# A change to a kernel

A Trainium2 kernel in Tile for eight cores. Each change is traced through the code before it is run; then its result is given, and at the end why.

## The inputs

From the reference program:

~~~python
kernel_name = 'mk_macaron_d2_jaxref_r8_182807'
~~~

The reference program's inputs, by name, type and shape, before any split over the cores:

~~~text
L0_attn_x: bfloat16 [8, 512, 128]
L0_attn_w_in: bfloat16 [128, 512]
L0_attn_conv_w: bfloat16 [256, 1, 4]
L0_attn_conv_b: bfloat16 [256]
L0_attn_w_B: bfloat16 [256, 16]
L0_attn_w_C: bfloat16 [16, 256]
L0_attn_w_out: bfloat16 [256, 128]
L0_ffn_W1: bfloat16 [8, 128, 512]
L0_ffn_b1: bfloat16 [8, 512]
L0_ffn_W2: bfloat16 [8, 512, 128]
L0_ffn_b2: bfloat16 [8, 128]
L0_ffn_gate_W: bfloat16 [128, 8]
L0_ffn_shared_W: bfloat16 [128, 128]
L0_ffn_shared_b: bfloat16 [128]
L0_ffn_gamma: bfloat16 [128]
L0_ffn_beta: bfloat16 [128]
L1_attn_w_attn: bfloat16 [128, 2056]
L1_attn_w_proj: bfloat16 [1024, 128]
L1_attn_ln_w: bfloat16 [64]
L1_ffn_router_w: bfloat16 [8, 128]
L1_ffn_w1: bfloat16 [8, 128, 512]
L1_ffn_b1: bfloat16 [8, 512]
L1_ffn_w2: bfloat16 [8, 512, 128]
L1_ffn_b2: bfloat16 [8, 128]
~~~

## The kernel

This version passes the check below. Parts that the changes do not touch are left out, as marked.

~~~python
import numpy as np
import ml_dtypes
import concourse.bass as bass
import concourse.tile as tile
from concourse import mybir
ACT = mybir.ActivationFunctionType
ALU = mybir.AluOpType
AX = mybir.AxisListType
DT = mybir.dt
BF = DT.bfloat16
FH = DT.float16
F32 = DT.float32
GROUP = [list(range(8))]
CAP = 768.0
BIAS = {
    "A50": -2, "A51": 10, "F10": 290, "F11": 289, "F30": 148, "F31": 220, "F40": 197, "F41": 207, "F60":
    244, "F61": 120, "G50": -53, "G51": 106, "H50": 41, "H51": -63, "P10": -11, "P11": -229, "P30":
    -175, "P31": -119, "P50": 166, "P51": -96, "S20": -133, "S21": 50, "X10": -28, "X11": -176, "X30":
    -25, "X31": -153, "X40": 114, "X41": -188, "X60": -167, "X61": 78, "out": -182, "w": -28, "warm":
    3000, "wl": -298,
}
HEAD_STEP = 1500
TABLE_PENALTY = 44000
def input_shard_spec():
    return {"L0_attn_x": (("core_a", "core_b", "hbm"), None, None)}
def _consts():
    i = np.arange(128)
    ident = np.eye(128)
    tri = (i[:, None] <= i[None, :]).astype(np.float64)
    low = (i[:, None] > i[None, :]).astype(np.float64)
    cen = ident - 1.0 / 128
    neg = np.where(i[:, None] > i[None, :], -1e30, 0.0)
    ones = np.ones((128, 128))
    dup = (i[:, None] % 64 == i[None, :] % 64).astype(np.float64)
    T = 512
    div = 2.0 * np.pi / float(T) ** (np.arange(0, 64, 2, dtype=np.float32) / 64)
    ang = np.arange(T, dtype=np.float32)[:, None] * np.asarray(div, dtype=np.float32)[None, :]
    cos = np.repeat(np.cos(ang), 2, axis=-1).T
    sin = np.repeat(np.sin(ang), 2, axis=-1).T
    tab = np.concatenate([cos, sin], 0)
    bmat = np.concatenate([ident, tri, low, neg, ones, cen, dup, ident / 128, ones / 128, tri - ident], 1).astype(ml_dtypes.bfloat16)
    hmat = np.concatenate([ident] + [tab], 1).astype(np.float16)
    pm = np.zeros((8, 8), np.float32)
    for r in range(8):
        pm[r, :r] = 1.0
    fmat = np.concatenate([ident, np.tile(np.arange(8), (128, 1))], 1).astype(np.float32)
    return bmat, hmat, pm, fmat
class Lazy:
    __slots__ = ("t", "chain", "shape", "count")
    def __init__(self, t, chain, shape, count):
        self.t, self.chain, self.shape, self.count = t, chain, shape, count
    def __getitem__(self, idx):
        shape, count = None, None
        if self.shape is not None:
            ix = idx if isinstance(idx, tuple) else (idx,)
            shape = []
            for d, i in enumerate(ix):
                if isinstance(i, slice):
                    a, b, st = i.indices(self.shape[d])
                    shape.append((b - a + st - 1) // st)
            shape += list(self.shape[len(ix):])
            count = int(np.prod(shape))
        return Lazy(self.t, self.chain + (("__getitem__", (idx,), {}),), shape, count)
    def rearrange(self, *a, **k):
        return Lazy(self.t, self.chain + (("rearrange", a, k),), None, self.count)
    def unsqueeze(self, d):
        sh = None if self.shape is None else list(self.shape[:d]) + [1] + list(self.shape[d:])
        return Lazy(self.t, self.chain + (("unsqueeze", (d,), {}),), sh, self.count)
    def to_broadcast(self, sh):
        return Lazy(self.t, self.chain + (("to_broadcast", (sh,), {}),), list(sh), int(np.prod(sh)))
    def real(self):
        x = self.t.get()
        for name, a, k in self.chain:
            x = getattr(x, name)(*a, **k)
        return x
class LTile(Lazy):
    __slots__ = ("pool", "dt", "name", "tag", "bufs", "obj", "left", "writers", "readers", "psum")
    def __init__(self, pool, shape, dt, name, tag, bufs, psum):
        super().__init__(self, (), list(shape), int(np.prod(shape)))
        self.pool, self.dt, self.name, self.tag, self.bufs, self.psum = pool, dt, name, tag, bufs, psum
        self.obj, self.left, self.writers, self.readers = None, 0, [], []
    def get(self):
        if self.obj is None:
            kw = {} if self.tag is None else {"tag": self.tag, "bufs": self.bufs}
            self.obj = self.pool.tile(self.shape, self.dt, name=self.name, **kw)
        return self.obj
class Op:
    __slots__ = ("eng", "fn", "cost", "deps", "succ", "tiles", "rank", "idx", "ndep", "ready", "extra", "table", "bias", "ph", "step")
def _res(v):
    return v.real() if isinstance(v, Lazy) else v
class Recorder:
    def __init__(self, tc):
        self.tc, self.ops, self.tiles = tc, [], []
        self.loads, self.bytes, self.ph, self.step = 0, 0, "w", 0
    def tile(self, pool, shape, dt, name, tag=None, bufs=None, psum=False):
        t = LTile(pool, shape, dt, name, tag, bufs, psum)
        self.tiles.append(t)
        return t
    def add(self, eng, cost, fn, reads, writes, extra=0.0, table=None):
        op = Op()
        op.table, op.ph, op.step = table, self.ph, self.step
        op.eng, op.cost, op.fn, op.extra = eng, cost, fn, extra
        op.idx, op.deps, op.succ = len(self.ops), {}, []
        rt = {r.t for r in reads}
        wt = {w.t for w in writes}
        for t in rt:
            for w in t.writers:
                op.deps[w] = True
        for t in wt:
            for w in t.writers:
                if w.eng == eng:
                    op.deps.setdefault(w, False)
            for r in t.readers:
                if r is not op:
                    op.deps.setdefault(r, r.eng != eng)
        for t in rt:
            t.readers.append(op)
        for t in wt:
            t.writers.append(op)
        op.tiles = list(rt | wt)
        for t in op.tiles:
            t.left += 1
        self.ops.append(op)
        return op
    def emit(self):
        ops = self.ops
        for op in ops:
            for d in op.deps:
                d.succ.append(op)
        def lat(a, b, true):
            if a.eng == b.eng:
                return (127.0 if true and a.eng != "P" else 0.0) + a.extra
            return (190.0 if true else 100.0) + a.extra
        for op in reversed(ops):
            op.bias = 1000.0 * BIAS.get(op.ph, 0) - HEAD_STEP * op.step
            op.rank = 0.01 + op.cost + max((s.rank + lat(op, s, s.deps[op]) for s in op.succ), default=0.0)
        engs = ("P", "A", "V", "G", "D")
        free = {e: 0.0 for e in engs}
        avail = {e: [] for e in engs}
        used = {}
        frees = []
        for op in ops:
            op.ndep, op.ready = len(op.deps), 0.0
            if op.ndep == 0:
                avail[op.eng].append(op)
        order = []
        t = 0.0
        have = set()
        table = None
        while len(order) < len(ops):
            for f in [f for f in frees if f[0] <= t]:
                used[f[1]] -= 1
                frees.remove(f)
            progress = False
            for e in engs:
                if free[e] > t:
                    continue
                best, top = None, 0.0
                for op in avail[e]:
                    sw = op.table is not None and op.table != table
                    val = op.rank + op.bias - 0.05 * op.idx - (TABLE_PENALTY if sw else 0.0)
                    if op.ready > t or (best is not None and val <= top):
                        continue
                    need = {}
                    for x in op.tiles:
                        if x.tag is not None and x not in have:
                            need[x.tag] = need.get(x.tag, 0) + 1
                    lim = {x.tag: x.bufs for x in op.tiles if x.tag is not None}
                    if all(used.get(k, 0) + n <= lim[k] for k, n in need.items()):
                        best, top = op, val
                if best is None:
                    continue
                op = best
                avail[e].remove(op)
                order.append(op)
                end = t + op.cost
                if op.table is not None and op.table != table:
                    end += 1283.0
                    table = op.table
                free[e] = end
                for x in op.tiles:
                    if x.tag is not None and x not in have:
                        have.add(x)
                        used[x.tag] = used.get(x.tag, 0) + 1
                    x.left -= 1
                    if x.left == 0 and x.tag is not None:
                        frees.append((end + 100.0, x.tag))
                for s in op.succ:
                    s.ndep -= 1
                    s.ready = max(s.ready, end + lat(op, s, s.deps[op]))
                    if s.ndep == 0:
                        avail[s.eng].append(s)
                progress = True
            if progress:
                continue
            nxt = [free[e] for e in engs if free[e] > t]
            nxt += [o.ready for e in engs for o in avail[e] if o.ready > t]
            nxt += [f[0] for f in frees if f[0] > t]
            if not nxt:
                raise RuntimeError("schedule stuck %s %s" % (used, [(o.eng, o.idx, [(x.name, x.tag) for x in o.tiles if x not in have]) for e in engs for o in avail[e]][:30]))
            t = min(nxt)
        self.span = max(free.values())
        with self.tc.manual_schedule():
            for op in order:
                op.fn()
class Eng:
    def __init__(self, rec, key, eng):
        self._r, self._k, self._e = rec, key, eng
    def __getattr__(self, m):
        def call(*a, cost=None, after=(), **k):
            out = k["out"] if "out" in k else a[0]
            ins = [v for v in list(a[1:]) + [v for n, v in k.items() if n != "out"] if isinstance(v, Lazy)]
            outs = [out] if isinstance(out, Lazy) else []
            r = self._r
            if cost is None:
                cost = self.estimate(m, out, ins, k)
            ins = ins + list(after)
            extra = 0.0
            if m == "dma_start":
                extra = 2000.0
                if outs:
                    r.loads += 1
                    r.bytes += out.count * 2
                    extra += max(0.0, r.bytes / 360.0 - 379.0 * r.loads)
            fn = getattr(self._e, m)
            def go():
                fn(*[_res(v) for v in a], **{n: _res(v) for n, v in k.items()})
            table = None
            if m == "activation":
                f = a[2]
                table = 1 if f in (ACT.Gelu, ACT.Tanh) else 2 if f == ACT.Exp else 3 if f == ACT.Ln else None
            return r.add(self._k, cost, go, ins, outs, extra, table)
        return call
    def estimate(self, m, out, ins, k):
        if self._k == "D":
            return 400.0
        n = 768 if out.count is None else out.count // out.t.shape[0]
        if out.shape is not None:
            n = out.count // out.shape[0]
        ps = out.t.psum or any(i.t.psum for i in ins)
        wide = out.t.dt in (F32,) or any(i.t.dt in (F32,) and i.count and i.count > 4096 for i in ins)
        e = self._k
        if e == "P":
            slow = any(i.t.dt == F32 for i in ins)
            return max(n, 40) * (1.3 if slow else 0.545) + 3.0
        if e == "A":
            return 55.0 + n * 0.83 + (95.0 if any(i.t.dt == F32 and i.t.shape[-1] < 4 for i in ins) else 0.0)
        if e == "V":
            if m in ("bn_stats",):
# ... lines 250 to 255 left out
            if m == "tensor_tensor_scan":
                return 70.0 + 2.1 * n
            if m in ("scalar_tensor_tensor", "tensor_scalar") and n == 128:
                return 263.0
            if ps or wide:
# ... lines 261 to 264 left out
        if e == "G":
            if m == "memset":
                return 30.0 + 0.8 * n
            if m == "tensor_tensor" and n <= 2:
                return 664.0
            return 110.0 + n * (3.0 if m == "tensor_scalar" and wide else 2.1 if wide else 1.75)
        return 400.0
def kernel(tc, ins, outs):
    nc = tc.nc
    out = outs[0]
    with (
# ... lines 276 to 278 left out
        tc.psum_pool(name="pa", bufs=2) as pa,
        tc.psum_pool(name="pb", bufs=2) as pb,
        tc.psum_pool(name="pc", bufs=2) as pc,
    ):
        rec = Recorder(tc)
        V, S, P, G, D = (Eng(rec, k, e) for k, e in (("V", nc.vector), ("A", nc.scalar), ("P", nc.tensor),
                                                   ("G", nc.gpsimd), ("D", nc.sync)))
        class Pool:
            def __init__(self, pool, bufs, psum=False):
                self.pool, self.bufs, self.psum = pool, bufs, psum
            def tile(self, shape, dt, name, tag=None, bufs=None):
                if tag is None and self.bufs > 1:
                    tag = name
                return rec.tile(self.pool, shape, dt, name, tag, bufs or self.bufs, self.psum)
        cp, wp, xp = Pool(cp, 1), Pool(wp, 2), Pool(xp, 2)
        pa, pb, pc = Pool(pa, 2, True), Pool(pb, 2, True), Pool(pc, 2, True)
        bmat_np, hmat_np, pm_np, fmat_np = _consts()
        bmat_d = nc.inline_tensor(bmat_np, name="c_bmat")
# ... lines 297 to 300 left out
        x0 = [cp.tile([128, 2, 128], BF, name=f"x0_{hf}") for hf in range(2)]
        xv = ins["L0_attn_x"][0].rearrange("(f p c) d -> f p c d", p=128, c=2)
        D.dma_start(out=x0[0][:], in_=xv[0])
        bmat = cp.tile([128, 10 * 128], BF, name="bmat")
        D.dma_start(out=bmat[:], in_=bmat_d[:, :])
        hmat = cp.tile([128, 640], FH, name="hmat")
        D.dma_start(out=hmat[:], in_=hmat_d[:, :])
        fmat = cp.tile([128, 136], F32, name="fmat")
        D.dma_start(out=fmat[:], in_=fmat_d[:, :])
        identb, tri, low, neg, ones, cen, dup, ident128, ones128, trs = [
            bmat[:, i * 128:(i + 1) * 128] for i in range(10)]
        identh = hmat[:, 0:128]
# ... lines 313 to 315 left out
        def load(name, shape, ap, eng=None):
            t = cp.tile(shape, BF, name="w_" + name)
            (eng or D).dma_start(out=t[:], in_=ap)
            return t
        gW = load("gate", [128, 8], ins["L0_ffn_gate_W"][:, :])
        b1_0 = load("b1_0", [8, 512], ins["L0_ffn_b1"][:, :])
        W1_0, W1_1 = [], []
        W2_0 = cp.tile([128, 8, 4, 128], BF, name="W2_0")
        W2_1 = cp.tile([128, 8, 4, 128], BF, name="W2_1")
        def load_w(W1, W2, n1, n2, q):
            t = wp.tile([128, 2, 512], BF, name="W1r", tag="W1r", bufs=4)
            D.dma_start(out=t[:], in_=ins[n1][2 * q:2 * q + 2].rearrange("e p h -> p e h"))
            W1 += [t[:, 0, :], t[:, 1, :]]
            D.dma_start(out=W2[:, 2 * q:2 * q + 2],
                        in_=ins[n2][2 * q:2 * q + 2].rearrange("e (p j) d -> p e j d", j=4))
        load_w(W1_0, W2_0, "L0_ffn_W1", "L0_ffn_W2", 0)
        shW = load("shW", [128, 128], ins["L0_ffn_shared_W"][:, :])
        shb = load("shb", [1, 128], ins["L0_ffn_shared_b"][:].unsqueeze(0))
        b2_0 = load("b2_0", [8, 128], ins["L0_ffn_b2"][:, :])
        D.dma_start(out=x0[1][:], in_=xv[1])
        for q in range(1, 4):
            load_w(W1_0, W2_0, "L0_ffn_W1", "L0_ffn_W2", q)
        gam = load("gam", [128, 128], ins["L0_ffn_gamma"][:].unsqueeze(0).to_broadcast([128, 128]))
        bet = load("bet", [128, 128], ins["L0_ffn_beta"][:].unsqueeze(0).to_broadcast([128, 128]))
        w_in = load("w_in", [128, 512], ins["L0_attn_w_in"][:, :])
        cw = wp.tile([128, 2, 512], BF, name="W1r", tag="W1r", bufs=4)[:].rearrange("p a b -> p (a b)")
        D.dma_start(out=cw, in_=ins["L0_attn_conv_w"].rearrange("c o k -> o (c k)").to_broadcast([128, 1024]))
        cb = load("cb", [128, 2], ins["L0_attn_conv_b"][:].rearrange("(k p) -> p k", p=128))
        wB = load("wB", [128, 2, 16], ins["L0_attn_w_B"].rearrange("(k p) n -> p k n", p=128))
# ... lines 345 to 353 left out
        lnw = cp.tile([128, 1], BF, name="lnw")
        D.dma_start(out=lnw[0:64, :], in_=ins["L1_attn_ln_w"][:].unsqueeze(1))
        D.dma_start(out=lnw[64:128, :], in_=ins["L1_attn_ln_w"][:].unsqueeze(1))
        pmask = cp.tile([128, 8], F32, name="pmask")
        D.dma_start(out=pmask[:], in_=pm_d[bass.ds(pid, 1), :].to_broadcast([128, 8]))
        mhalf = cp.tile([128, 8], F32, name="mhalf")
        G.memset(mhalf[:], -0.5)
        onesb = cp.tile([128, 1], F32, name="onesb")
        G.memset(onesb[:], 1.0)
        dec = cp.tile([16, 256], F32, name="dec")
        G.memset(dec[:], 0.9)
        W1p_0 = [cp.tile([128, 4, 128], FH, name=f"W1p0_{e}") for e in range(8)]
        W1p_1 = [cp.tile([128, 4, 128], FH, name=f"W1p1_{e}") for e in range(8)]
        gsum0 = cp.tile([128, 8], F32, name="gsum0")
        gsum1 = cp.tile([128, 8], F32, name="gsum1")
        shWp = cp.tile([128, 128], FH, name="shWp")
        gam2 = cp.tile([128, 128], F32, name="gam2")
        bet2 = cp.tile([128, 128], F32, name="bet2")
        wk = cp.tile([128, 4, 256], FH, name="wk")
        cbf = cp.tile([128, 2], F32, name="cbf")
        cbh = cp.tile([128, 2], F32, name="cbh")
        rT = cp.tile([128, 8], BF, name="rT")
        wst = cp.tile([128, 24, 2, 64], BF, name="wst")
        wv = cp.tile([128, 8, 64], FH, name="wv")
        wvs = cp.tile([128, 8], F32, name="wvs")
        lnwf = cp.tile([128, 1], F32, name="lnwf")
        wpl = cp.tile([128, 8, 128], FH, name="wpl")
        vaug = [cp.tile([128, 2, 8, 65], FH, name=f"vaug{hf}") for hf in range(2)]
        kk = [[cp.tile([128, 2, 256], FH, name=f"kk{hf}{g}") for g in range(4)] for hf in range(2)]
        Wt = [cp.tile([128, 8, n], BF, name=f"Wt{hf}") for hf, n in ((0, 384), (1, 896))]
        ysb = [[cp.tile([128, 2, 4, 65], BF, name=f"ysb{hf}{g}") for g in range(4)] for hf in range(2)]
        def tile_c(w=512, dtype=F32):
            return pc.tile([128, w], dtype, name="ps_c", tag="c")
        def tile_b(w=512, dtype=F32):
            return pb.tile([128, w], dtype, name="ps_b", tag="b")
        def tile_a():
            return pa.tile([128, 1024], F32, name="ps_a", tag="a")
        def gather(dst, src, rd=None, rs=None):
            def go():
                d, m = dst.get(), src.get()
                dv = d[:].rearrange(rd) if rd else d[:]
                mv = m[:].rearrange(rs) if rs else m[:]
                with tc.collective(replica_groups=GROUP, shared_outs=[d[:]], sems=1) as cc:
                    (recv,) = cc.sems
                    cc.remote_dma_broadcast_einops(dv, mv, remote_sem=recv, repeat="R p f -> S p R f")
                    cc.wait_inc(recv, 16, acquire=[d[:]])
            rec.add("G", 900.0, go, [src], [dst], 2500.0)
        def colsum(dst, w):
            ps = tile_c()
            P.matmul(ps[:, 0:8], ones, w, start=True, stop=True)
            V.tensor_copy(dst, ps[:, 0:8])
        def prep_sh():
            ps = tile_c()
            P.matmul(ps[:, 0:128], cen, shW[:], start=True, stop=False)
            P.matmul(ps[:, 0:128], ones128[0:1, :], shb[:], start=False, stop=True)
            V.tensor_copy(shWp[:], ps[:, 0:128])
        def prep_w1(dst, W1, b1, e):
            ps = tile_b()
            P.matmul(ps[:], cen, W1[e], start=True, stop=False)
            P.matmul(ps[:], ident128[0:8, e:e + 1].to_broadcast([8, 128]), b1[:], start=False, stop=True)
            S.copy(dst[e][:], ps[:].rearrange("p (q j) -> p j q", j=4))
        def prep_ssm():
            for k in range(4):
                V.tensor_tensor(wk[:, k, :], w_in[:, 0:256], cw.rearrange("p (c k) -> p k c", k=4)[:, k, :], ALU.mult)
            V.tensor_copy(cbf[:], cb[:])
            V.tensor_scalar(cbh[:], cb[:], 0.5, None, ALU.mult)
        def prep_l1():
            ps = tile_c(1024, BF)
            P.transpose(ps[:, 0:8], rW[:], identb[0:8, 0:8])
            V.tensor_copy(rT[:], ps[:, 0:8])
            colsum(gsum1[:], rT[:])
        def prep_attn():
# ... lines 426 to 432 left out
            V.tensor_reduce(wvs[:], wvr, AX.X, ALU.add)
            V.scalar_tensor_tensor(wv[:], wvs[:].unsqueeze(2).to_broadcast([128, 8, 64]), -1.0 / 64, wvr,
                                   ALU.mult, ALU.add)
            V.tensor_copy(lnwf[:], lnw[:])
# ... lines 437 to 439 left out
        def stats(x, nm):
            st = wp.tile([128, 2, 6], F32, name="st", tag=f"st{nm}")
            mv = wp.tile([128, 2, 2], F32, name="mv", tag=f"mv{nm}")
            ve = wp.tile([128, 2], F32, name="ve", tag=f"ve{nm}")
            rs = wp.tile([128, 2], F32, name="rs", tag=f"rs{nm}")
            for c in range(2):
                V.bn_stats(st[:, c, :], x[:, c, :])
            for c in range(2):
                V.bn_aggr(mv[:, c, :], st[:, c, :])
            V.tensor_scalar(ve[:], mv[:, :, 1], 1e-5, None, ALU.add)
            G.tensor_tensor(rs[:], ve[:], mhalf[:, 0:2], ALU.pow)
            return mv, rs
        def ln_T(x, wide=False):
            mv, rs = stats(x, "n")
            xn = wp.tile([128, 2, 128], F32 if wide else FH, name="xn", tag="xnw" if wide else "xn")
            ps = tile_c(512, F32) if wide else tile_c(1024, FH)
            for c in range(2):
                V.tensor_scalar(xn[:, c, :], x[:, c, :], mv[:, c, 0:1], rs[:, c:c + 1], ALU.subtract, ALU.mult)
                P.transpose(ps[:, c * 128:(c + 1) * 128], xn[:, c, :], idf if wide else identh)
            return ps
        def front(x, w, gsum):
            psT = ln_T(x, True)
            hi = wp.tile([128, 256], FH, name="hi", tag="hi", bufs=4)
            S.activation(hi[:], psT[:, 0:256], ACT.Identity, bias=onesb[:, 0:1])
            lo = wp.tile([128, 256], FH, name="lo", tag="lo")
# ... lines 465 to 470 left out
            lg = wp.tile([128, 2, 8], F32, name="lg", tag="lg")
            V.tensor_tensor(lg[:], pl[:, 0:16].rearrange("p (c e) -> p c e", c=2),
                            gsum[:].unsqueeze(1).to_broadcast([128, 2, 8]), ALU.subtract)
            mx = wp.tile([128, 2, 8], F32, name="mx", tag="mx")
            ix = wp.tile([128, 2, 8], DT.uint32, name="ix", tag="ix")
            ixf = wp.tile([128, 2, 2], F32, name="ixf", tag="ixf")
# ... lines 477 to 481 left out
        def onehot(ixf, k, dtype, nm):
            oh = wp.tile([128, 2, 8], dtype, name="oh", tag="oh" + nm, bufs=4)
            V.tensor_tensor(oh[:], iota8.unsqueeze(1).to_broadcast([128, 2, 8]),
                            ixf[:, :, k:k + 1].to_broadcast([128, 2, 8]), ALU.is_equal)
            return oh
        def comb_b2(comb, b2):
            pt = tile_c()
            for c in range(2):
                P.transpose(pt[0:8, c * 128:(c + 1) * 128], comb[:, c, :], idf)
            cT = wp.tile([8, 256], FH, name="cT", tag="cT")
            V.tensor_copy(cT[:], pt[0:8, 0:256])
            p2 = tile_c()
            for c in range(2):
                sl = slice(c * 128, (c + 1) * 128)
                P.matmul(p2[:, sl], cT[:, sl], b2[:], start=True, stop=True)
            return p2[:, 0:256].rearrange("p (c d) -> p c d", c=2)
        def front0(x):
            hi, lg, mx, ixf = front(x, gW[:], gsum0)
            mid = wp.tile([128, 2], F32, name="mid", tag="mid")
            V.tensor_tensor(mid[:], mx[:, :, 0], mx[:, :, 1], ALU.add)
            dd = wp.tile([128, 2, 8], F32, name="dd", tag="dd")
            V.scalar_tensor_tensor(dd[:], mid[:].unsqueeze(2).to_broadcast([128, 2, 8]), -0.5, lg[:],
                                   ALU.mult, ALU.add)
            th = wp.tile([128, 2, 8], F32, name="th", tag="th")
# ... lines 506 to 508 left out
            sel = wp.tile([128, 2, 8], F32, name="sel", tag="sel")
            V.scalar_tensor_tensor(sel[:], oh[:], 1.0, oh2[:], ALU.mult, ALU.add)
            V.scalar_tensor_tensor(th[:], th[:], 1.0, sel[:], ALU.add, ALU.mult)
            comb = wp.tile([128, 2, 8], F32, name="comb", tag="comb", bufs=4)
# ... lines 513 to 516 left out
            sh = wp.tile([128, 2, 128], F32, name="sh", tag="sh")
            S.activation(sh[:].rearrange("p c d -> p (c d)"), psh[:, 0:256], ACT.Gelu)
            p2 = comb_b2(comb, b2_0)
            acc = wp.tile([128, 2, 128], F32, name="acc", tag="acc", bufs=3)
            V.scalar_tensor_tensor(acc[:], sh[:], 0.5, p2, ALU.mult, ALU.add)
            return hi, comb, acc
        def experts(hi, comb, acc, W1p, W2, prep=None):
            hts = {}
            def mm1(e):
                if prep:
                    prep(e)
                ht = wp.tile([128, 4, 256], FH, name="ht", tag="ht", bufs=5)
                ps = tile_a()
                for j in range(4):
                    P.matmul(ps[:, j * 256:(j + 1) * 256], W1p[e][:, j, :], hi[:], start=True, stop=True)
                S.activation(ht[:].rearrange("p j t -> p (j t)"), ps[:], ACT.Gelu)
                hts[e] = ht
# ... lines 534 to 557 left out
        def post0(x, acc):
            xb = wp.tile([128, 2, 128], F32, name="xb", tag="xb")
            G.tensor_tensor(xb[:], x[:], bet2[:].unsqueeze(1).to_broadcast([128, 2, 128]), ALU.add)
            mv, rs = stats(acc, "o")
            t = wp.tile([128, 2, 128], F32, name="t", tag="t")
            xn = xp.tile([128, 2, 128], F32, name="xnew", tag="x", bufs=5)
            for c in range(2):
                V.scalar_tensor_tensor(t[:, c, :], acc[:, c, :], mv[:, c, 0:1], gam2[:], ALU.subtract, ALU.mult)
                V.scalar_tensor_tensor(xn[:, c, :], t[:, c, :], rs[:, c:c + 1], xb[:, c, :], ALU.mult, ALU.add)
            return xn
        prev = {}
        def ssm(hf, x):
            psT = ln_T(x)
            xt = wp.tile([128, 259], FH, name="xt", tag="xt")
# ... lines 572 to 584 left out
            th = wp.tile([128, 4, 256], FH, name="thx", tag="thx")
# ... lines 586 to 589 left out
            xz = wp.tile([128, 4, 256], FH, name="xz", tag="xz")
# ... lines 591 to 596 left out
            h = wp.tile([16, 256], FH, name="h", tag="h")
# ... lines 598 to 604 left out
            yy = wp.tile([128, 2, 256], FH, name="yy", tag="yy")
# ... lines 606 to 612 left out
            xn = xp.tile([128, 2, 128], F32, name="xnew", tag="x", bufs=5)
            V.tensor_tensor(xn[:], po[:, 0:256].rearrange("p (c d) -> p c d", c=2), x[:], ALU.add)
            return xn
        def front1(x):
            hi, lg, mx, ixf = front(x, rT[:], gsum1)
            oh = onehot(ixf, 0, BF, "b")
            dd = wp.tile([128, 2, 8], F32, name="dd", tag="dd")
            V.tensor_tensor(dd[:], lg[:], mx[:, :, 0:1].to_broadcast([128, 2, 8]), ALU.subtract)
            th = wp.tile([128, 2, 8], F32, name="th", tag="th")
            S.activation(th[:], dd[:], ACT.Tanh, scale=0.5)
            dn = wp.tile([128, 2, 8], F32, name="dn", tag="dn")
            V.tensor_scalar(dn[:], th[:], -1.0, 1.0, ALU.mult, ALU.add)
            rd = wp.tile([128, 2, 8], F32, name="rd", tag="rd")
            V.reciprocal(rd[:], dn[:])
            V.scalar_tensor_tensor(th[:], th[:], 1.0, rd[:], ALU.add, ALU.mult)
            sm = wp.tile([128, 2], F32, name="sm", tag="sm")
            V.tensor_reduce(sm[:], th[:], AX.X, ALU.add)
            pr = wp.tile([128, 2], F32, name="pr", tag="pr")
            V.reciprocal(pr[:], sm[:])
            comb = wp.tile([128, 2, 8], F32, name="comb", tag="comb", bufs=4)
            V.scalar_tensor_tensor(comb[:], pr[:].unsqueeze(2).to_broadcast([128, 2, 8]), 0.5, oh[:],
                                   ALU.mult, ALU.mult)
            p2 = comb_b2(comb, b2_1)
            acc = wp.tile([128, 2, 128], F32, name="acc", tag="acc", bufs=3)
            V.tensor_copy(acc[:], p2)
            return hi, comb, acc, oh
        def exchange(ohs, nm):
            pcn = tile_c()
            seq = [oh[:, c, :] for oh in ohs for c in range(2)]
            for i, o in enumerate(seq):
                P.matmul(pcn[:, 32:40], ones, o, start=(i == 0), stop=(i == 3), after=seq)
            mine = wp.tile([128, 8], F32, name="mine", tag="mine")
            V.tensor_copy(mine[:], pcn[:, 32:40])
            every = wp.tile([128, 8, 8], F32, name="every", tag="every" + nm, bufs=1)
            gather(every, mine)
            pcm = tile_c()
            for c in range(4):
                o = pcm[:, c * 8:c * 8 + 8]
                h0 = c - c % 2
                for c2 in range(h0):
                    P.matmul(o, ones, seq[c2], start=(c2 == 0), stop=False, after=seq)
                P.matmul(o, tri, seq[h0], start=(h0 == 0), stop=False, after=seq)
                P.matmul(o, tri if c % 2 else trs, seq[h0 + 1], start=False, stop=True)
            om = wp.tile([128, 8, 8], F32, name="om", tag="om")
            V.tensor_tensor(om[:], every[:].rearrange("p r e -> p e r"),
                            pmask[:].unsqueeze(1).to_broadcast([128, 8, 8]), ALU.mult)
            off = wp.tile([128, 8], F32, name="off", tag="off")
            V.tensor_reduce(off[:], om[:], AX.X, ALU.add)
            pos = wp.tile([128, 4, 8], F32, name="pos", tag="pos")
            V.tensor_tensor(pos[:], pcm[:, 0:32].rearrange("p (c e) -> p c e", c=4),
                            off[:].unsqueeze(1).to_broadcast([128, 4, 8]), ALU.add)
            for hf in range(2):
                V.tensor_tensor(pos[:, 2 * hf:2 * hf + 2, :], pos[:, 2 * hf:2 * hf + 2, :], ohs[hf][:], ALU.mult)
            kept = wp.tile([128, 4], F32, name="kept", tag="kept")
# ... lines 667 to 669 left out
        def post1(hf, x, acc, kept, last=False):
            xn = xp.tile([128, 2, 128], BF if last else F32, name="xnew", tag="xf" if last else "x",
                         bufs=2 if last else 5)
            for c in range(2):
                V.scalar_tensor_tensor(xn[:, c, :], acc[:, c, :], kept[:, 2 * hf + c:2 * hf + c + 1], x[:, c, :],
                                       ALU.mult, ALU.add)
            return xn
        gates, ngates = {}, {}
        aTs = [[], []]
        NS = (384, 896)
        def att_pre(hf, x):
            psT = ln_T(x)
            xt = wp.tile([128, 256], FH, name="hi", tag="hi", bufs=4)
# ... lines 683 to 686 left out
            z = wp.tile([128, 16], F32, name="z", tag="z")
            V.tensor_scalar(z[:], pg[:, 0:16], 6.906768, None, ALU.add)
            za = wp.tile([128, 16], F32, name="za", tag="za")
            V.scalar_tensor_tensor(za[:], z[:], -1.0, z[:], ALU.mult, ALU.max)
            ze = wp.tile([128, 16], F32, name="ze", tag="ze")
            S.activation(ze[:], za[:], ACT.Exp, scale=-1.0)
            zl = wp.tile([128, 16], F32, name="zl", tag="zl")
            S.activation(zl[:], ze[:], ACT.Ln, bias=onesb[:, 0:1])
            lg = wp.tile([128, 2, 8], FH, name="lga", tag="lga")
            V.scalar_tensor_tensor(lg[:].rearrange("p c h -> p (c h)"), z[:], 0.0, zl[:], ALU.min, ALU.subtract)
            nlg = wp.tile([128, 2, 8], FH, name="nlg", tag="nlg")
# ... lines 698 to 703 left out
            for q, (j, i) in enumerate(prs):
                o = pB[:, q * 8:q * 8 + 8]
                P.matmul(o, low, gates[j], start=True, stop=(i == j + 1))
                for m in range(j + 1, i):
                    P.matmul(o, ones, gates[m], start=False, stop=(m == i - 1))
            Bp = wp.tile([128, 5, 8], F32, name="Bp", tag="Bp")
            S.activation(Bp[:, 0:len(prs), :].rearrange("p q h -> p (q h)"), pB[:, 0:8 * len(prs)], ACT.Exp)
            off = {}
            n = 0
# ... lines 713 to 717 left out
            for i in (2 * hf, 2 * hf + 1):
                o = off[(i, i)]
                pd = tile_a()
                for g in range(2):
                    for h in range(4):
                        P.matmul(pd[:, g * 512 + h * 128:g * 512 + (h + 1) * 128],
                                 gates[i][:, g * 4 + h:g * 4 + h + 1].to_broadcast([128, 128]), tri,
                                 start=(h == 0), stop=False)
                    P.matmul(pd[:, g * 512:(g + 1) * 512], tri,
                             ngates[i][:, g * 4:g * 4 + 4].unsqueeze(2).to_broadcast([128, 4, 128]),
                             start=False, stop=False)
                    P.matmul(pd[:, g * 512:(g + 1) * 512], identb, neg.unsqueeze(1).to_broadcast([128, 4, 128]),
                             start=False, stop=True)
                S.activation(Wt[hf][:, :, o:o + 128], pd[:].rearrange("p (h t) -> p h t", h=8), ACT.Exp)
                if i > 0:
                    pe = tile_a()
                    for h in range(8):
                        P.matmul(pe[:, h * 128:(h + 1) * 128], gates[i][:, h:h + 1].to_broadcast([128, 128]), tri,
                                 start=True, stop=True)
                    E = wp.tile([128, 8, 128], BF, name="E", tag="E", bufs=2)
                    S.activation(E[:].rearrange("p h t -> p (h t)"), pe[:], ACT.Exp)
                    for q, (j, i2) in enumerate(prs):
                        if i2 == i:
                            oo = off[(j, i)]
                            if j == 1:
                                for h in range(8):
                                    S.activation(Wt[hf][:, h, oo:oo + 128], E[:, h, :], ACT.Copy,
                                                 scale=Bp[:, q, h:h + 1], cost=293.0)
                                continue
                            eng = V if hf == 0 else G
                            eng.tensor_tensor(Wt[hf][:, :, oo:oo + 128], E[:],
                                              Bp[:, q, :].unsqueeze(2).to_broadcast([128, 8, 128]), ALU.mult,
                                              cost=1150.0 if hf == 0 else 1850.0)
            for c in range(2):
                pv = tile_b()
                P.matmul(pv[:], xt[:, c * 128:(c + 1) * 128], wv[:].rearrange("p h d -> p (h d)"), start=True, stop=True)
                S.copy(vaug[hf][:, c, :, 0:64], pv[:].rearrange("p (h d) -> p h d", d=64))
            tb = tab2[hf].unsqueeze(1).to_broadcast([128, 2, 256])
            for g in range(4):
                pk = tile_b()
# ... lines 758 to 760 left out
                kst = wp.tile([128, 2, 256], FH, name="kst", tag="kst", bufs=3)
                if hf == 0:
                    V.tensor_tensor(kst[:], pk[:].rearrange("p (r t) -> p r t", r=2), tb, ALU.mult)
                else:
                    krw = wp.tile([128, 2, 256], FH, name="krw", tag="krw")
                    S.copy(krw[:].rearrange("p r t -> p (r t)"), pk[:])
                    G.tensor_tensor(kst[:], krw[:], tb, ALU.mult, cost=1100.0)
                pk2 = tile_c()
                P.matmul(pk2[:], dup, kst[:].rearrange("p r t -> p (r t)"), start=True, stop=True)
                S.copy(kk[hf][g][:].rearrange("p r t -> p (r t)"), pk2[:])
            mxs = [wp.tile([128, 2, 4], F32, name="mxs", tag="mxs", bufs=8) for _ in range(4)]
            return xt, tb, mxs, off
        def att_head(hf, h, st):
# ... lines 774 to 779 left out
            qt = wp.tile([128, 2, 256], FH, name="qt", tag=f"qt{hf}", bufs=3)
            V.tensor_tensor(qt[:], pq[:].rearrange("p (r t) -> p r t", r=2), tb, ALU.mult)
            aT = wp.tile([128, 2, n], BF, name="aT", tag=f"aT{hf}", bufs=3)
            aTs[hf].append(aT)
            if hf == 0:
                ps = tile_a()
# ... lines 786 to 790 left out
            else:
                for r in range(2):
# ... lines 793 to 799 left out
                    S.activation(aT[:, r, :], ps[:, 0:896], ACT.Square, scale=0.125)
            V.tensor_tensor(aT[:], aT[:], Wt[hf][:, h, :].unsqueeze(1).to_broadcast([128, 2, n]), ALU.mult)
            mt = wp.tile([128, 2, 256], BF, name="mt", tag="mt", bufs=3)
            if hf == 0:
                V.tensor_tensor(mt[:, :, 128:256], aT[:, :, 128:256], aT[:, :, 256:384], ALU.max)
                m0 = [aT[:, r, 0:128] for r in range(2)]
            else:
                V.tensor_tensor(mt[:], aT[:, :, 0:256], aT[:, :, 256:512], ALU.max)
                V.tensor_tensor(mt[:], mt[:], aT[:, :, 512:768], ALU.max)
                V.tensor_tensor(mt[:, :, 128:256], mt[:, :, 128:256], aT[:, :, 768:896], ALU.max)
                m0 = [mt[:, r, 0:128] for r in range(2)]
            pm = tile_c(1024, BF)
            for c in range(2):
                for r in range(2):
                    o = (c * 2 + r) * 128
                    P.transpose(pm[:, o:o + 128], m0[r] if c == 0 else mt[:, r, 128:256], identb, after=[mt])
            V.tensor_reduce(mxs[h // 2][:, :, 2 * (h % 2):2 * (h % 2) + 2], pm[:, 0:512].rearrange("p (c r s) -> p c r s", c=2, r=2),
                            AX.X, ALU.max)
            po = tile_b()
            for c in range(2):
                i = 2 * hf + c
                for r in range(2):
                    o = (c * 2 + r) * 65
                    for j in range(i + 1):
                        f = off[(j, i)]
                        P.matmul(po[:, o:o + 65], aT[:, r, f:f + 128], vaug[j // 2][:, j % 2, h, :],
                                 start=(j == 0), stop=(j == i))
            S.copy(ysb[hf][h // 2][:, :, 2 * (h % 2):2 * (h % 2) + 2, :], po[:, 0:260].rearrange("p (c r d) -> p c r d", c=2, r=2))
        def att_group(hf, g, st, yTs):
            mxs, y = st[2], ysb[hf][g]
            hs = slice(4 * g, 4 * g + 4)
            ysq = wp.tile([128, 2, 4, 64], BF, name="ysq", tag="ysq")
            S.activation(ysq[:], y[:, :, :, 0:64], ACT.Square)
            dd = wp.tile([128, 2, 4], F32, name="ddn", tag="ddn")
            V.scalar_tensor_tensor(dd[:], mxs[g][:], 1e-6, y[:, :, :, 64], ALU.mult, ALU.add)
            V.scalar_tensor_tensor(dd[:], dd[:], 1e-9, dd[:], ALU.mult, ALU.mult)
            ss = wp.tile([128, 2, 4], F32, name="ss", tag="ss")
            V.tensor_reduce(ss[:], ysq[:], AX.X, ALU.add)
            V.scalar_tensor_tensor(ss[:], ss[:], 1.0 / 64, dd[:], ALU.mult, ALU.add)
            rr = wp.tile([128, 2, 4], F32, name="rr", tag="rr")
            G.tensor_tensor(rr[:].rearrange("p c h -> p (c h)"), ss[:].rearrange("p c h -> p (c h)"), mhalf[:], ALU.pow,
                            cost=1620.0)
            yn = wp.tile([128, 2, 4, 64], FH, name="yn", tag="yn")
            G.tensor_tensor(yn[:], y[:, :, :, 0:64], rr[:].unsqueeze(3).to_broadcast([128, 2, 4, 64]), ALU.mult,
                            cost=1000.0)
            pt = tile_c(1024, FH)
            for k in range(2):
                for c in range(2):
                    o = (k * 2 + c) * 128
                    P.transpose(pt[:, o:o + 128], yn[:, c, 2 * k:2 * k + 2, :].rearrange("p r d -> p (r d)"), identh)
            yT = wp.tile([128, 512], FH, name="yT", tag=f"yT{hf}", bufs=4)
            S.copy(yT[:], pt[:, 0:512])
            yTs.append(yT)
        def att_post(hf, x, yTs):
            xn = xp.tile([128, 2, 128], F32, name="xnew", tag="x", bufs=5)
            px = tile_c()
            for c in range(2):
                for g in range(4):
                    for k in range(2):
                        yk = yTs[g][:, k * 256:(k + 1) * 256].rearrange("d (p c) -> d c p", c=2)
                        P.matmul(px[:, c * 128:(c + 1) * 128], yk[:, c, :], wpl[:, 2 * g + k, :],
                                 start=(g == 0 and k == 0), stop=(g == 3 and k == 1), after=yTs)
            V.tensor_tensor(xn[:], px[:, 0:256].rearrange("p (c d) -> p c d", c=2), x[:], ALU.add)
            return xn
        rec.ph = "warm"
        wsb = cp.tile([128, 4], F32, name="wsb")
        S.activation(wsb[:, 0:1], onesb[:], ACT.Tanh)
        wz = wp.tile([128, 512], BF, name="wz", tag="ysq")
        V.memset(wz[:], 0.0)
        pz = tile_a()
        for i in range(8):
            P.matmul(pz[:, 0:512], wz[:, 0:128], wz[:], start=True, stop=True, cost=430.0)
        V.tensor_copy(wsb[:, 1:2], pz[:, 0:1])
        rec.ph = "w"
        xs = list(x0)
        colsum(gsum0[:], gW[:])
        G.tensor_scalar(gam2[:], gam[:], 0.5, None, ALU.mult)
        G.tensor_scalar(bet2[:], bet[:], 0.5, None, ALU.mult)
        prep_sh()
        for e in range(8):
            prep_w1(W1p_0, W1_0, b1_0, e)
        prep_ssm()
        rec.ph = "wl"
        prep_l1()
        for e in range(8):
            prep_w1(W1p_1, W1_1, b1_1, e)
        prep_attn()
        def layer0(nm):
            for hf in range(2):
                rec.ph = f"F{nm}{hf}"
                f = front0(xs[hf])
                rec.ph = f"X{nm}{hf}"
                experts(*f, W1p_0, W2_0)
                rec.ph = f"P{nm}{hf}"
                xs[hf] = post0(xs[hf], f[2])
        def layer1(nm, last=False):
            f = []
            for hf in range(2):
                rec.ph = f"F{nm}{hf}"
                f.append(front1(xs[hf]))
            kept = exchange([f[0][3], f[1][3]], nm)
            for hf in range(2):
                rec.ph = f"X{nm}{hf}"
                experts(*f[hf][:3], W1p_1, W2_1)
                xs[hf] = post1(hf, xs[hf], f[hf][2], kept, last)
        layer0("1")
        for hf in range(2):
            rec.ph = f"S2{hf}"
            xs[hf] = ssm(hf, xs[hf])
        layer0("3")
        layer1("4")
        st = []
        for hf in range(2):
            rec.ph = f"A5{hf}"
            st.append(att_pre(hf, xs[hf]))
        for hf in range(2):
            yTs = []
            for h in range(8):
                rec.ph, rec.step = f"H5{hf}", h
                att_head(hf, h, st[hf])
                if h % 2:
                    rec.ph = f"G5{hf}"
                    att_group(hf, h // 2, st[hf], yTs)
            rec.ph, rec.step = f"P5{hf}", 0
            xs[hf] = att_post(hf, xs[hf], yTs)
        layer1("6", True)
        rec.ph = "out"
        allx = [wp.tile([128, 8, 2, 128], BF, name=f"allx{hf}", tag="aT1", bufs=3) for hf in range(2)]
        ov = out.rearrange("r (f p c) d -> f p r (c d)", p=128, c=2)
        for hf in range(2):
            gather(allx[hf], xs[hf], "p r c d -> p r (c d)", "p c d -> p (c d)")
            for q in range(2):
                D.dma_start(out=ov[hf][:, 4 * q:4 * q + 4],
                            in_=allx[hf][:, 4 * q:4 * q + 4].rearrange("p r c d -> p r (c d)"))
        rec.emit()
~~~

## The check

Each version is built for the chip and then run in the instruction-level simulator with its race detector on. The run must end, and the outputs must be finite and agree with the reference within bounds. A version can fail by a data race, a semaphore race, a deadlock, NaN or inf, wrong values, a read of memory that it has not written, or a refusal by the build. The simulator fills memory that was never written with NaN and refuses most reads of bytes that still belong to an earlier tile. Tile gives a tile its slot at its first write; tiles of one tag take their slots in the order in which the code first writes them, while other ready work may be reordered; a deadlock over slots is found when the kernel is built.

## Change 1, to the kernel above

~~~diff
--- before.py
+++ after.py
@@ -13,14 +13,16 @@
 GROUP = [list(range(8))]
 CAP = 768.0
 BIAS = {
-    "A50": -2, "A51": 10, "F10": 290, "F11": 289, "F30": 148, "F31": 220, "F40": 197, "F41": 207, "F60":
-    244, "F61": 120, "G50": -53, "G51": 106, "H50": 41, "H51": -63, "P10": -11, "P11": -229, "P30":
-    -175, "P31": -119, "P50": 166, "P51": -96, "S20": -133, "S21": 50, "X10": -28, "X11": -176, "X30":
-    -25, "X31": -153, "X40": 114, "X41": -188, "X60": -167, "X61": 78, "out": -182, "w": -28, "warm":
-    3000, "wl": -298,
+    "A50": 35, "A51": 30, "F10": 375, "F11": 280, "F30": 189, "F31": 200, "F40": 285, "F41": 294, "F60":
+    267, "F61": 242, "G50": -86, "G51": 222, "H50": 106, "H51": -109, "P10": -99, "P11": -275, "P30":
+    -154, "P31": 6, "P50": 19, "P51": -60, "S20": -78, "S21": -28, "X10": -27, "X11": -298, "X30": 4,
+    "X31": -47, "X40": 207, "X41": -166, "X60": -199, "X61": 99, "out": -316, "w": -29, "warm": 3003,
+    "wl": -271,
 }
-HEAD_STEP = 1500
-TABLE_PENALTY = 44000
+HEAD_STEP = 5000
+TABLE_PENALTY = 19000
+FILL_COLS = 3800.0
+FILL_SLOTS = 2
 def input_shard_spec():
     return {"L0_attn_x": (("core_a", "core_b", "hbm"), None, None)}
 def _consts():
@@ -146,8 +148,11 @@
         order = []
         t = 0.0
         have = set()
+        window, cols = [], 0.0
+        left = sum(op.eng == "P" for op in ops)
+        done = 0
         table = None
-        while len(order) < len(ops):
+        while done < len(ops):
             for f in [f for f in frees if f[0] <= t]:
                 used[f[1]] -= 1
                 frees.remove(f)
@@ -169,10 +174,26 @@
                     if all(used.get(k, 0) + n <= lim[k] for k, n in need.items()):
                         best, top = op, val
                 if best is None:
+                    if e == "P" and left > 0 and t > 1000.0 and used.get("b", 0) < FILL_SLOTS:
+                        while window and window[0][0] < t - 3413.0:
+                            cols -= window.pop(0)[1]
+                        if cols < FILL_COLS:
+                            order.append(self.filler)
+                            free[e] = t + 140.0
+                            used["b"] = used.get("b", 0) + 1
+                            frees.append((t + 340.0, "b"))
+                            window.append((t, 256.0))
+                            cols += 256.0
+                            progress = True
                     continue
                 op = best
+                if e == "P":
+                    left -= 1
+                    window.append((t, (op.cost - 3.0) / 0.545))
+                    cols += window[-1][1]
                 avail[e].remove(op)
                 order.append(op)
+                done += 1
                 end = t + op.cost
                 if op.table is not None and op.table != table:
                     end += 1283.0
@@ -864,11 +885,12 @@
         rec.ph = "warm"
         wsb = cp.tile([128, 4], F32, name="wsb")
         S.activation(wsb[:, 0:1], onesb[:], ACT.Tanh)
-        wz = wp.tile([128, 512], BF, name="wz", tag="ysq")
+        wz = cp.tile([128, 128], BF, name="wz")
         V.memset(wz[:], 0.0)
         pz = tile_a()
-        for i in range(8):
-            P.matmul(pz[:, 0:512], wz[:, 0:128], wz[:], start=True, stop=True, cost=430.0)
+        for i in range(7):
+            P.matmul(pz[:, 0:512], wz[:], wz[:].unsqueeze(1).to_broadcast([128, 4, 128]), start=True, stop=True,
+                     cost=430.0)
         V.tensor_copy(wsb[:, 1:2], pz[:, 0:1])
         rec.ph = "w"
         xs = list(x0)
@@ -931,4 +953,11 @@
             for q in range(2):
                 D.dma_start(out=ov[hf][:, 4 * q:4 * q + 4],
                             in_=allx[hf][:, 4 * q:4 * q + 4].rearrange("p r c d -> p r (c d)"))
+        def fill():
+            t = pb.pool.tile([128, 512], F32, name="ps_b", tag="b", bufs=2)
+            for i in range(2):
+                nc.tensor.matmul(t[:, 0:128], wz[:].real(), wz[:].real(), start=True, stop=True)
+        rec.filler = Op()
+        rec.filler.eng, rec.filler.fn, rec.filler.cost, rec.filler.idx = "P", fill, 140.0, -1
+        rec.filler.tiles, rec.filler.deps, rec.filler.ready, rec.filler.ph = [], {}, 0.0, "fill"
         rec.emit()
~~~

### Trace

1. The hunks in order:
 - `BIAS`, `HEAD_STEP` and `TABLE_PENALTY` get new numbers. They touch only the order that `emit` chooses. `FILL_COLS` and `FILL_SLOTS` are new.
 - `emit` gains `window`, `cols`, `left` and `done`. The loop now ends on `done < len(ops)`.
 - When P has nothing to issue, `emit` may append `self.filler`, which is charged to `used["b"]` and freed at t + 340.
 - A real P op lowers `left` and enters `window`. Each real op raises `done`.
 - `wz` moves from tag `ysq` in `wp`, [128, 512], to `cp`, [128, 128] BF. Seven warm matmuls use a broadcast moving operand.
 - `fill` allocates a `pb` tile of tag "b" and issues two matmuls into its columns 0 to 127. `rec.filler` is an `Op` built by hand.

2. Do the constants alter any dependency? They enter only `op.bias` and the value `val`. An op enters `avail` only when `s.ndep == 0`, so each order is a topological order of `op.deps`. All 34 phase keys of the old table are in the new one, and `BIAS.get(op.ph, 0)` would tolerate a missing key. Tile derives semaphores from the emitted accesses. The new numbers can therefore change values only where recorded dependencies are incomplete. `add` makes a reader depend on every earlier writer, and a writer on every earlier reader. It omits only writer-writer edges across engines. In the printed code the tiles with writers on several engines are written in separate regions: `Wt` by A, V and G at different `o`/`oo` columns, and `wsb` in columns 0 and 1. Printed lines give no conflict.

3. Can the new order get stuck on slots? An op is taken only if `used.get(k, 0) + n <= lim[k]`, so capacity is never exceeded. A greedy order could still reach the state in which no tile can be freed, and then `raise RuntimeError("schedule stuck ...` fires. Whether these numbers reach it cannot be computed here, because ops in front, experts, ssm and others are left out. The numbers look like the result of a search that itself runs `emit`, but that is no proof. This stays a small residual risk.

4. Can fillers make the loop endless? Real work is bounded by `done`. If everything real stalls, fillers add 256 columns every 140 ns. After 15 of them `cols` is 3840, and `cols < FILL_COLS` fails against 3800. That takes 2100 ns, inside the 3413 ns window. If no other events occur, `nxt` then empties and the error is raised. In ordinary running, `free["P"]` gives the next event time. The slot limit also binds: two fillers, at t and t + 140, hold both slots until t + 340. At that event one entry leaves `frees`, so `used["b"]` goes from 2 to 1. No count goes negative, since each decrement matches one increment.

5. Is the list edit inside the `frees` scan safe? The scan iterates over a fresh list made by the comprehension. Two equal tuples would be removed one each. It closes there.

6. Is the filler op complete? `order` elements are used only by `op.fn()` in the final loop, and `fn` is set. All the assigned attributes (`eng`, `fn`, `cost`, `idx`, `tiles`, `deps`, `ready`, `ph`) are in `Op.__slots__`. `rec` has no slots, so `rec.filler` is legal, and it is set before `rec.emit()`. It never enters `ops`, so `left` and `done` do not count it. `left` is a local integer, distinct from `x.left`.

7. Who writes `wz` before a filler reads it? `V.memset(wz[:], 0.0)` has no dependencies and phase "warm", a bias of 3003 × 1000. The other biases peak at 375 × 1000. At t = 0 V is free, so the memset is taken in the first pass, apart from any other warm V op; the only one is `V.tensor_copy(wsb[:, 1:2], ...)`, which waits on `pz`. Fillers require `t > 1000.0`. The memset precedes every filler in `order`, and covers all 128 × 128 elements. Tile then orders the matmul reads after it. `wz[:].real()` goes through `get`, which returns the same `obj`.

8. Does `wz` stay valid for the whole kernel? Under tag `ysq` it would have shared two slots with `att_group`. Now `cp.tile` leaves the tag `None` with bufs 1, and the name `wz` is used once. The growth is 256 bytes per partition. The `ysq` slot is still 2·4·64·2 = 1024 bytes, the size the old `wz` had, so no tag changes size.

9. Are the operands legal? The filler multiplies [128, 128] BF by [128, 128] BF into 128 fp32 columns in PSUM. The warm matmul streams [128, 4, 128], 512 columns, into `pz[:, 0:512]`, one 2 KiB bank. The same 3-D moving form feeds `pd[:, g * 512:(g + 1) * 512]` with `neg`. `Lazy.unsqueeze` and `to_broadcast` keep a shape, and `cost=430.0` bypasses `estimate`. PE may write only PSUM, and does.

10. Do the PSUM banks fit? Tag "a" is 4 KiB × 2, four banks; "b" two; "c" two: eight in all. The filler is [128, 512] F32, 2 KiB, with tag "b" and bufs 2, so it takes one of the existing two banks. `pb` in `fill` is the wrapper, and `pb.pool` is the real pool.

11. Can a filler overwrite a live "b" tile or deadlock? Take one live tile b0 whose copy on A is still unordered: `used["b"]` is 1, so a filler takes the second slot. For 340 model ns the count is 2; a further filler then takes the freed slot. Does it wait for b0? Slots come from a free pool, so the released one serves, not the oldest. In emitted order every release that the count relies on is already behind: `frees` gets an entry only when `x.left == 0`, that is when all accessors are ordered. A slot wait thus points backward in the one emitted order, and backward waits cannot form a cycle. If the real A engine lags the model, PE merely stalls.

12. Does the filler disturb `has_written`? The Trainium skill (PSUM page) states that `first_mm` clears the bits of the whole bank over the quadrants written. The bank is the filler's own slot, and no other tile is live there. An open group in the other "b" bank is untouched. A later tile such as `prep_w1` opens with `start=True` over 512 columns, so filler zeros are not added. The experts' second matmul is left out, and its start flags are not seen.

13. Is an unread PSUM tile a fault? No printed rule demands a reader; `wsb` is likewise written and never read. The next tile in the slot must follow the two matmuls, on the same PE queue, where the skill's TensorE page says MATMULs complete in program order. Its other accessors depend on its own writer.

14. Do the gathers survive the reorder? `every4` and `every6` have separate tags with bufs 1. `allx` in tag `aT1` is remotely written after the last `post1`, whose `kept` needs exchange 6, which needs every core's `front1` after both `att_post`. So every core is past attention by data. All cores run one identical order, so the gathers match.

15. Weighing: no certain fault is found. The riskiest new access is the filler's write into a rotating "b" bank; it closes on `used.get("b", 0) < FILL_SLOTS` with the entry in `frees` made only after all accessors are ordered. What remains is a stuck schedule or a slot-order surprise at build. The forecast is a pass.

Verdict before the run: it passes the check (chance of passing: 82 in 100).

### Result

The version passed the check.

## Why change 1 passed

A near version read memory that it had not written, or went out of bounds:

~~~text
concourse.bass_interp.WorkerFailure: Worker process crashed during simulation: 1 (exit code 1), 2 (exit code 1), 3 (exit code 1), 4 (exit code 1), 5 (exit code 1), 6 (exit code 1), 8 (exit code 1)
Worker 1 raised RuntimeError: Attempt to read data for sbuf tensor bmat_117 (id: 6) accessed memory that's uninitialized
(The other workers' errors are in this exception's `raised`, and on stderr.)
~~~

From that version to this one:

~~~diff
--- before.py
+++ after.py
@@ -175,5 +175,5 @@
                         best, top = op, val
                 if best is None:
-                    if e == "P" and left > 0 and used.get("b", 0) < FILL_SLOTS:
+                    if e == "P" and left > 0 and t > 1000.0 and used.get("b", 0) < FILL_SLOTS:
                         while window and window[0][0] < t - 3413.0:
                             cols -= window.pop(0)[1]
@@ -886,9 +886,10 @@
         wsb = cp.tile([128, 4], F32, name="wsb")
         S.activation(wsb[:, 0:1], onesb[:], ACT.Tanh)
-        wz = wp.tile([128, 512], BF, name="wz", tag="ysq")
+        wz = cp.tile([128, 128], BF, name="wz")
         V.memset(wz[:], 0.0)
         pz = tile_a()
         for i in range(7):
-            P.matmul(pz[:, 0:512], wz[:, 0:128], wz[:], start=True, stop=True, cost=430.0)
+            P.matmul(pz[:, 0:512], wz[:], wz[:].unsqueeze(1).to_broadcast([128, 4, 128]), start=True, stop=True,
+                     cost=430.0)
         V.tensor_copy(wsb[:, 1:2], pz[:, 0:1])
         rec.ph = "w"
@@ -956,5 +957,5 @@
             t = pb.pool.tile([128, 512], F32, name="ps_b", tag="b", bufs=2)
             for i in range(2):
-                nc.tensor.matmul(t[:, 0:128], ones.real(), identb.real(), start=True, stop=True)
+                nc.tensor.matmul(t[:, 0:128], wz[:].real(), wz[:].real(), start=True, stop=True)
         rec.filler = Op()
         rec.filler.eng, rec.filler.fn, rec.filler.cost, rec.filler.idx = "P", fill, 140.0, -1
~~~

A filler is appended straight to `order`. It has no `deps` and never passes the `ndep` test, so nothing in the recorder places it after the writer of its operands. Tile sees accesses in the order in which `op.fn()` runs, so a filler emitted before that writer reads bytes never written, with no later edge to repair it.

The near version did this. `fill` read `ones` and `identb`, both slices of `bmat`, which a `D.dma_start` loads, and its guard had no time bound. `engs` lists "P" first and "D" last, so at t = 0 an idle P takes a filler before any load is emitted. The message, "sbuf tensor bmat_117 ... uninitialized", fits. It names no instruction, but every reader of `bmat` made through `add` depends on that load, so only the filler can read it first.

Two changes close it together. The operand is now `wz`, filled by `V.memset(wz[:], 0.0)`, which has no inputs and the dominant "warm" bias, so V takes it at t = 0. `t > 1000.0` keeps fillers behind that pass; without it P would still precede V. Putting `wz` in `cp` without a tag gives it a slot of its own, where under tag `ysq` `emit` would count its slot as free for `att_group` although later fillers still read `wz`. The deciding rule comes from the code of `emit` and from the stated check; the message confirms it.

On a chip. No chip run of this version is shown, and a pass in the simulator leaves that open.

The trace in hindsight. The forecast was right. Step 7 decided it.

Step 2, "are written in separate regions", is false: `aT` and `front1`'s `th` are written by S and rewritten in place by V. V also reads them, so `add` records the edge.

Step 4, "That takes 2100 ns", is false: with two slots held 340 ns each, fillers start at 0, 140, 340, 480, so the fifteenth starts at 2380 ns and ends at 2520, still inside 3413.

Step 11, "`frees` gets an entry only when `x.left == 0`", is false: the filler runs `frees.append((t + 340.0, "b"))`. `order.append(self.filler)` comes before it, and `fill` makes both its accesses at that place in `order`, so the conclusion holds.

Step 3 could not compute the schedule; the pass settles that it does not stick. Step 12 left the experts' flags open; the pass shows no wrong values in the simulator.

To carry over. When a scheduler inserts instructions outside its own dependency graph, check that every operand's writer is emitted before the earliest possible insertion, counting the order in which engines are visited, and that the scheduler's own slot count does not take the operand's slot as free while inserted instructions still read it.
